# Placement of the window-index constant used to build target one-hot marks in the source and edge sweeps

A Trainium2 kernel in raw Bass, reviewed for correctness before it was run.

## The reference

~~~python
import numpy as np
import jax
import jax.numpy as jnp
def _softmax(x, axis=-1):
    return jax.nn.softmax(x, axis=axis)
def _gelu(x):
    return jax.nn.gelu(x, approximate=True)
def _silu(x):
    return jax.nn.silu(x)
def _sigmoid(x):
    return jax.nn.sigmoid(x)
def _layernorm(x, axis=-1, eps=1e-05):
    m = jnp.mean(x, axis=axis, keepdims=True)
    v = jnp.var(x, axis=axis, keepdims=True)
    return (x - m) / jnp.sqrt(v + eps)
def _scatter_add(tgt, idx, src, axis=0):
    return tgt.at[idx].add(src)
def _segment_sum(src, seg, n):
    return jax.ops.segment_sum(src, seg, n)
kernel_name = 'mk_gnn_resnorm_d4_gnn_r8_49c298'
def setup_inputs(seed: int=0):
    np.random.seed(seed)
    _w = jnp.asarray
    def _rec_inputs():
        import jax
        import jax.numpy as jnp
        _gk = jax.random.key(seed)
        x = -0.0005121 + 1.001 * jax.random.normal(jax.random.fold_in(_gk, 1), (12500, 32), jnp.float32)
        _s = jax.random.randint(jax.random.fold_in(_gk, 2), (200000,), 0, 12500, jnp.int32)
        _d = jax.random.randint(jax.random.fold_in(_gk, 3), (200000,), 0, 12500, jnp.int32)
        _loop = jnp.arange(12500, dtype=jnp.int32)
        src = jnp.concatenate([_s, _d, _loop])
        dst = jnp.concatenate([_d, _s, _loop])
        _o = jnp.argsort(dst, stable=True)
        src = src[_o]
        dst = dst[_o]
        edge_attr_32 = -8.16379e-05 + 0.999858 * jax.random.normal(jax.random.fold_in(_gk, 12), (412500, 32), jnp.float32)
        edge_weight = jax.random.uniform(jax.random.fold_in(_gk, 14), (412500,), jnp.float32, 0.0, 1)
        return (x, src, dst, edge_attr_32, edge_weight)
    x, src, dst, edge_attr_32, edge_weight = _rec_inputs()
    def _L0_gnn_setup():
        import jax, jax.numpy as jnp
        import numpy as np
        N_NODES = 12500
        N_EDGES = 200000
        D_FEAT = 32
        key = jax.random.key(seed)
        k1, k2, k3 = jax.random.split(key, 3)
        features = jax.random.normal(k1, (N_NODES, D_FEAT), dtype=jnp.float32)
        src = jax.random.randint(k2, (N_EDGES,), 0, N_NODES, dtype=jnp.int64)
        dst = jax.random.randint(k3, (N_EDGES,), 0, N_NODES, dtype=jnp.int64)
        return {'features': features, 'src': src, 'dst': dst}
    _L0_gnn_all = _L0_gnn_setup()
    _L0_gnn_in = {k: v for k, v in _L0_gnn_all.items() if k in ()}
    del _L0_gnn_all
    def _L1_gnn_setup():
        import jax, jax.numpy as jnp
        import numpy as np
        N_NODES = 12500
        N_EDGES = 400000
        D = 32
        N_LAYERS = 5
        def _gine_layer(x, edge_attr, src, dst, eps_l, W1_l, b1_l, W2_l, b2_l, n_nodes):
            msg = jax.nn.relu(x[src] + edge_attr)
            agg = jax.ops.segment_sum(msg, dst, num_segments=n_nodes)
            h = (1.0 + eps_l) * x + agg
            h = jax.nn.relu(h @ W1_l.T + b1_l)
            return h @ W2_l.T + b2_l
        key = jax.random.key(seed)
        ks = jax.random.split(key, 8)
        x = jax.random.normal(ks[0], (N_NODES, D), dtype=jnp.float32)
        edge_attr = jax.random.normal(ks[1], (N_EDGES, D), dtype=jnp.float32)
        edge_index = jax.random.randint(ks[2], (2, N_EDGES), 0, N_NODES, dtype=jnp.int64)
        eps = jnp.zeros((N_LAYERS,), dtype=jnp.float32)
        scale = 1.0 / np.sqrt(D)
        W1 = jax.random.normal(ks[3], (N_LAYERS, D, D), dtype=jnp.float32) * scale
        b1 = jax.random.normal(ks[4], (N_LAYERS, D), dtype=jnp.float32) * scale
        W2 = jax.random.normal(ks[5], (N_LAYERS, D, D), dtype=jnp.float32) * scale
        b2 = jax.random.normal(ks[6], (N_LAYERS, D), dtype=jnp.float32) * scale
        return {'x': x, 'edge_attr': edge_attr, 'eps': eps, 'W1': W1, 'b1': b1, 'W2': W2, 'b2': b2, 'edge_index': edge_index}
    _L1_gnn_all = _L1_gnn_setup()
    _L1_gnn_in = {k: v for k, v in _L1_gnn_all.items() if k in ('eps', 'W1', 'b1', 'W2', 'b2')}
    del _L1_gnn_all
    def _L2_gnn_setup():
        import jax, jax.numpy as jnp
        import numpy as np
        N_NODES = 12500
        N_EDGES = 200000
        F_IN = 32
        F_OUT = 32
        key = jax.random.key(seed)
        kx, kr, kc, kv, kw = jax.random.split(key, 5)
        x = jax.random.normal(kx, (N_NODES, F_IN), dtype=jnp.float32)
        rows = jnp.sort(jax.random.randint(kr, (N_EDGES,), 0, N_NODES, dtype=jnp.int64))
        cols = jax.random.randint(kc, (N_EDGES,), 0, N_NODES, dtype=jnp.int64)
        vals = jax.random.uniform(kv, (N_EDGES,), dtype=jnp.float32)
        weight = jax.random.normal(kw, (F_IN, F_OUT), dtype=jnp.float32) / np.sqrt(F_IN)
        return {'x': x, 'rows': rows, 'cols': cols, 'vals': vals, 'weight': weight}
    _L2_gnn_all = _L2_gnn_setup()
    _L2_gnn_in = {k: v for k, v in _L2_gnn_all.items() if k in ('weight',)}
    del _L2_gnn_all
    def _L3_gnn_setup():
        import jax, jax.numpy as jnp
        import numpy as np
        N_NODES = 12500
        N_EDGES = 250000
        C = 32
        key = jax.random.key(seed)
        k1, k2, k3, k4 = jax.random.split(key, 4)
        x = jax.random.normal(k1, (N_NODES, C), dtype=jnp.float32)
        edge_index = jax.random.randint(k2, (2, N_EDGES), 0, N_NODES, dtype=jnp.int64)
        initrange = 0.1
        w_src = jax.random.uniform(k3, (C,), dtype=jnp.float32, minval=-initrange, maxval=initrange)
        w_tgt = jax.random.uniform(k4, (C,), dtype=jnp.float32, minval=-initrange, maxval=initrange)
        gate_bias = jnp.zeros((1,), dtype=jnp.float32)
        return {'x': x, 'edge_index': edge_index, 'w_src': w_src, 'w_tgt': w_tgt, 'gate_bias': gate_bias}
    _L3_gnn_all = _L3_gnn_setup()
    _L3_gnn_in = {k: v for k, v in _L3_gnn_all.items() if k in ('w_src', 'w_tgt', 'gate_bias')}
    del _L3_gnn_all
    return {'x': x, 'src': src, 'dst': dst, 'edge_attr_32': edge_attr_32, 'edge_weight': edge_weight, 'L1_gnn_eps': _L1_gnn_in['eps'], 'L1_gnn_W1': _L1_gnn_in['W1'], 'L1_gnn_b1': _L1_gnn_in['b1'], 'L1_gnn_W2': _L1_gnn_in['W2'], 'L1_gnn_b2': _L1_gnn_in['b2'], 'L2_gnn_weight': _L2_gnn_in['weight'], 'L3_gnn_w_src': _L3_gnn_in['w_src'], 'L3_gnn_w_tgt': _L3_gnn_in['w_tgt'], 'L3_gnn_gate_bias': _L3_gnn_in['gate_bias']}
def reference(x, src, dst, edge_attr_32, edge_weight, L1_gnn_eps, L1_gnn_W1, L1_gnn_b1, L1_gnn_W2, L1_gnn_b2, L2_gnn_weight, L3_gnn_w_src, L3_gnn_w_tgt, L3_gnn_gate_bias):
    import jax
    import jax.numpy as jnp
    def _L0_gnn_ref(features, src, dst):
        import jax, jax.numpy as jnp
        import numpy as np
        N_NODES = 12500
        N_EDGES = 200000
        D_FEAT = 32
        messages = features[src]
        h = jax.ops.segment_sum(messages, dst, num_segments=N_NODES)
        return h
    def _L1_gnn_ref(x, edge_attr, eps, W1, b1, W2, b2, edge_index):
        import jax, jax.numpy as jnp
        import numpy as np
        N_NODES = 12500
        N_EDGES = 400000
        D = 32
        N_LAYERS = 5
        def _gine_layer(x, edge_attr, src, dst, eps_l, W1_l, b1_l, W2_l, b2_l, n_nodes):
            msg = jax.nn.relu(x[src] + edge_attr)
            agg = jax.ops.segment_sum(msg, dst, num_segments=n_nodes)
            h = (1.0 + eps_l) * x + agg
            h = jax.nn.relu(h @ W1_l.T + b1_l)
            return h @ W2_l.T + b2_l
        src = edge_index[0]
        dst = edge_index[1]
        n_nodes = x.shape[0]
        out = x
        for l in range(N_LAYERS):
            out = jax.nn.relu(_gine_layer(x, edge_attr, src, dst, eps[l], W1[l], b1[l], W2[l], b2[l], n_nodes))
        return out
    def _L2_gnn_ref(x, rows, cols, vals, weight):
        import jax, jax.numpy as jnp
        import numpy as np
        N_NODES = 12500
        N_EDGES = 200000
        F_IN = 32
        F_OUT = 32
        gathered = x[cols] * vals[:, None]
        z = jax.ops.segment_sum(gathered, rows, num_segments=x.shape[0])
        return z @ weight
    def _L3_gnn_ref(x, edge_index, w_src, w_tgt, gate_bias):
        import jax, jax.numpy as jnp
        import numpy as np
        N_NODES = 12500
        N_EDGES = 250000
        C = 32
        N = x.shape[0]
        src = edge_index[0]
        dst = edge_index[1]
        ones = jnp.ones(src.shape[0], dtype=x.dtype)
        deg = jax.ops.segment_sum(ones, src, num_segments=N)
        deg_inv_sqrt = jnp.where(deg > 0, deg ** (-0.5), 0.0)
        norm = deg_inv_sqrt[src] * deg_inv_sqrt[dst]
        x_j = x[src]
        x_i = x[dst]
        gate = jax.nn.sigmoid(x_j @ w_src + x_i @ w_tgt + gate_bias[0])
        msg = (norm * gate)[:, None] * x_j
        out = jax.ops.segment_sum(msg, dst, num_segments=N)
        return out
    edge_index = jnp.stack([src, dst])
    x = _layernorm(x + _L0_gnn_ref(x, src, dst), axis=-1)
    x = _layernorm(x + _L1_gnn_ref(x, edge_attr_32, L1_gnn_eps, L1_gnn_W1, L1_gnn_b1, L1_gnn_W2, L1_gnn_b2, edge_index), axis=-1)
    x = _layernorm(x + _L2_gnn_ref(x, src, dst, edge_weight, L2_gnn_weight), axis=-1)
    x = _layernorm(x + _L3_gnn_ref(x, edge_index, L3_gnn_w_src, L3_gnn_w_tgt, L3_gnn_gate_bias), axis=-1)
    return x
_drawn_inputs = setup_inputs
def setup_inputs(seed=0):
    import zlib
    import numpy as np
    out = dict(_drawn_inputs(seed))
    spreads = {'L1_gnn_eps': (0.0, 0.8)}
    factors = {'L1_gnn_b1': 8.0, 'L1_gnn_b2': 2.786, 'L3_gnn_w_src': 8.0, 'L3_gnn_w_tgt': 8.0}
    for name, (base, spread) in spreads.items():
        noise = np.random.default_rng([zlib.crc32(name.encode()), seed]).standard_normal(out[name].shape)
        drawn = base * np.exp(spread * noise) if base else spread * noise
        out[name] = jnp.asarray(drawn.astype(out[name].dtype))
    for name, factor in factors.items():
        out[name] = (out[name] * factor).astype(out[name].dtype)
    return out
~~~

## The kernel before

This version passed the check below.

Parts that the change does not touch are left out, as marked.

~~~python
from contextlib import ExitStack
import concourse.bass as bass
from concourse import mybir
F32 = mybir.dt.float32
BF16 = mybir.dt.bfloat16
F8 = mybir.dt.float8e4
I32 = mybir.dt.int32
ALU = mybir.AluOpType
ACT = mybir.ActivationFunctionType
X = mybir.AxisListType.X
P = 128
D = 32
G = 62
EC = P * G
HB = 98
NP = HB * P
BG = 14
BPC = HB // BG
SBG = 10
SBPC = -(-HB // SBG)
ROWS = P * HB
REC = D + 1
WIN = 256
YA = D + 1
BANK = 512
EPS = 1e-5
TILE = 125
QUAD = 4
FILLS = 16
RUN = 8
SPANS = ((0, 16), (16, 32), (32, 48), (48, 62))
BATCH = 8
# ... lines 33 to 56 left out
def build_program(nc, x, src, dst, edge_attr, edge_weight, eps, w1, b1, w2, b2, w_lin, w_src, w_tgt,
                  gate_bias, out):
    N = x.shape[0]
    E = src.shape[0]
    L = eps.shape[0]
    NCH = -(-E // EC)
    TURNS = NCH // 2
    BLOCKS = NCH * BPC
    SBLOCKS = NCH * SBPC
    FULL = (NCH - 1) * EC
    LAST_P = (E - FULL) // G
    LAST_G = (E - FULL) % G
    NT = NP + 2 * P
    QUADS = E // (QUAD * TILE)
    TILES = QUAD * QUADS
    REST = N - (P - 1) * HB
    assert NCH % 2 == 0 and x.shape[1] == D and 0 < REST <= HB
    assert 96 <= LAST_P < P - 1 and LAST_G > 0 and E % (QUAD * TILE) == 0
    slot_dram = [nc.dram_tensor(f"slot_table{c}", (ROWS + EC, REC), F32, kind="Internal").ap() for c in range(NCH)]
    row_dram = nc.dram_tensor("row_table", (NCH, 2, HB, P), BF16, kind="Internal").ap()
    near_dram = nc.dram_tensor("source_marks", (NCH, P, HB * P // 2), BF16, kind="Internal").ap()
    far_dram = nc.dram_tensor("target_marks", (NCH, BPC, P, BG * P), BF16, kind="Internal").ap()
    w_dram = nc.dram_tensor("slot_weight", (NCH, P, HB), F32, kind="Internal").ap()
    x2p_dram = nc.dram_tensor("x2_parts", (NT, 3 * D), BF16, kind="Internal").ap()
    bp_dram = nc.dram_tensor("target_parts", (NT, 4), BF16, kind="Internal").ap()
    t_dram = nc.dram_tensor("node_table", (NT, D), F32, kind="Internal").ap()
    y_dram = nc.dram_tensor("gated_table", (NT, D + 2), F32, kind="Internal").ap()
    z_dram = nc.dram_tensor("sum_table", (NT, REC), F32, kind="Internal").ap()
    with ExitStack() as ctx:
        def sb(name, shape, dt=F32, scope=ctx):
            return scope.enter_context(nc.sbuf_tensor(name, shape, dt))
        def sem(name):
            return ctx.enter_context(nc.semaphore(name))
        banks = ctx.enter_context(nc.psum_tensor("banks", [P, 8, BANK], F32))
# ... lines 91 to 94 left out
        part_col = sb("part_col", [P, 3])
        iota_d = sb("iota_d", [P, WIN, 2], BF16)
        iota_r = sb("iota_r", [P, P, 2], BF16)
        zeros = sb("zeros", [P, BG * REC // 2])
# ... lines 99 to 149 left out
        hot_t = sb("hot_t", [P, 2, BG * P], BF16, mid)
        hot_d = sb("hot_d", [P, 2, BG // 2, WIN, 2], BF16, mid)
        msg = sb("msg", [P, 2, BG, 3 * D], BF16, mid)
        total = sb("total", [P, 2, BG, D], F32, mid)
# ... lines 154 to 164 left out
        hot_td = sb("hot_td", [P, 2, 2, BG * P], BF16, late)
        hot_d3 = sb("hot_d3", [P, 2, BG // 2, WIN, 2], BF16, late)
        hot_s = hot_d3[:, :, :, 0:P, :]
        total3 = sb("total3", [P, 2, BG, D], F32, late)
# ... lines 169 to 200 left out
        class GeneralRoom:
            def __init__(self, words):
                at = [0]
                def take(n, dt=F32):
                    at[0] += n
                    piece = words[0:TILE, at[0] - n:at[0]]
                    return piece if dt is F32 else piece.bitcast(dt)
                self.ends = take(2 * QUAD, I32).rearrange("p (a j) -> p a j", a=2)
                self.attr = take(QUAD * D).rearrange("p (j f) -> p j f", f=D)
# ... lines 210 to 223 left out
        def far(bank, first, n):
            return banks[:, bank, first:first + n].bitcast(BF16).rearrange("p (h t) -> p h t", t=2)
        words_of = lambda tile: tile[:, :, :].rearrange("p h t -> p (h t)").bitcast(F32)
        far_d = far(5, 0, WIN)
        groups = [range(h, min(h + 4, HB)) for h in range(0, HB, 4)]
        made, numbered, edges_in, x_in, cleared = (sem("made"), sem("numbered"), sem("edges_in"),
# ... lines 230 to 332 left out
        def _(sp):
# ... lines 334 to 394 left out
            for number in range(2, NCH):
                c = Chunk(number // 2, number % 2)
                if number < NCH - 1:
                    load_recs(c)
                else:
                    sp.wait_ge(scattered[c.slot], 16 * G * c.turn)
                    load_last_recs(c)
# ... lines 402 to 445 left out
            def load_chunk(q, chunk, par):
                base = window_base(sp, chunk + 1)
                if q == 0:
                    sp.dma_start(x_win[:, par, :, :], x2p_dram[bass.ds(base, WIN), :].rearrange(
                        "(a p) f -> p a f", p=P)).then_inc(chunk_in[0][par], 16)
                    sp.dma_start(w_chunk[:, par, :], w_dram[bass.ds(chunk, 1), :, :].rearrange(
                        "c p h -> (c p) h")).then_inc(chunk_in[0][par], 16)
                else:
                    with nc.allow_non_contiguous_dma(reason="rows of four"):
                        sp.dma_start(b_win[:, par, :, :], bp_dram[bass.ds(base, WIN), :].rearrange(
                            "(a p) f -> p a f", p=P)).then_inc(chunk_in[1][par], 16)
            def fast():
# ... lines 458 to 535 left out
        def _(pool):
# ... lines 537 to 547 left out
            for tile, pattern, base, mult in (
                    (part_col[:, 0:1], [[0, 1]], 0, 1), (part_col[:, 1:2], [[0, 1]], 1, 1),
                    (part_col[:, 2:3], [[0, 1]], 1 + P, 1), (iota_h[:, :, :], [[1, HB], [0, 2]], 0, 0),
                    (iota_r[:, :, :], [[1, P], [0, 2]], 0, 0), (iota_d[:, :, :], [[1, WIN], [0, 2]], 1, 0), (edge_no[:, :], [[1, G]], 0, G)):
                pool.iota(tile, pattern=pattern, base=base, channel_multiplier=mult,
                          allow_small_or_imprecise_dtypes=True).then_inc(numbered, 1)
            def scatter_chunk(c, loads):
                pool.wait_ge(ranked, c.number + 1)
                pool.wait_ge(recs_in[c.slot], 16 * (len(SPANS) + 1) * c.turn + 16 * loads)
                if c.turn == 0:
                    pool.wait_ge(slots_zeroed[c.slot], 16)
                else:
                    pool.wait_ge(slots_zeroed[0], tables_zeroed((c.number - 2) // BATCH))
                pool.tensor_copy(idx_now[:, c.slot, :], idx[:, c.number, :]).then_inc(staged, 1)
# ... lines 562 to 571 left out
            for number in range(NCH):
                scatter_chunk(Chunk(number // 2, number % 2), 4 if number == NCH - 1 else len(SPANS) + 1)
            for slot in (0, 1):
                pool.wait_ge(scattered[slot], 16 * G * TURNS)
            def fast():
                pool.wait_ge(flagged, 1)
            def general():
# ... lines 579 to 582 left out
                for layer in range(4):
# ... lines 584 to 586 left out
                    if layer:
                        pool.wait_ge(stored[layer - 1], 48 if layer == 3 else 16)
                    pool.wait_ge(z_zeroed, 16 * (layer + 1))
                    with pool.Fori(0, QUADS) as t:
                        wait_alone(pool, ends_in[layer], 32 * t + 32)
                        for j in range(QUAD):
                            near = 1 if layer == 2 else 0
                            pool.indirect_dma_start(
                                out=gen.got[:, 0:cols], out_offset=None, in_=table,
# ... lines 596 to 613 left out
        def _(dve):
# ... lines 615 to 650 left out
            dve.drain().then_inc(base_made, 1)
            v.tensor_scalar(spread[:, :], spread[:, :], WIN - 0.5, None, ALU.is_ge)
            dve.wait_ge(base_spread, 1)
            v.tensor_copy(base_all[:, :], banks[:, 3, 0:NCH])
# ... lines 655 to 665 left out
                                iota_h[:, :, :].unsqueeze(1).to_broadcast([P, 31, HB, 2]), ALU.is_equal
                                ).then_inc(hot_h_made, 1)
            def rank_chunk(c):
                dve.wait_ge(prefix_copied, FILLS * c.number + FILLS + 4)
                mine = before[:, c.slot]
                for first, end in ((0, 10), (10, 20), (20, 31)):
                    v.tensor_tensor(mine[:, first:end], mine[:, first:end], hot_h[:, c.slot, first:end], ALU.mult)
                    dve.drain()
                dve.wait_ge(moved_done, c.number + 1)
                v.tensor_tensor(moved[:, 0], hot_h[:, c.slot], by_h(pairs(lo, c)), ALU.mult)
                dve.drain()
                v.tensor_tensor(mine[:, :, 0:49, :], mine[:, :, 0:49, :], mine[:, :, 49:98, :], ALU.add)
                dve.drain()
                v.tensor_tensor(mine[:, :, 0:24, :], mine[:, :, 0:24, :], mine[:, :, 25:49, :], ALU.add)
                dve.drain()
                v.tensor_reduce(rank[:, :, :], mine[:, :, 0:25, :].rearrange("p a h t -> p a t h"), X, ALU.add)
                dve.drain().then_inc(before_used, 1)
                flat = rank[:, :, :].rearrange("p a t -> p (a t)")
                v.tensor_copy(rank_bf[:, :, :], rank[:, :, :])
                v.tensor_tensor(most[:, :], most[:, :], flat, ALU.max)
                v.scalar_tensor_tensor(out=spot[:, :], in0=flat, scalar=float(HB),
                                       in1=hi[:, bass.ds(c.number, 1), :].rearrange("p c g -> p (c g)"),
                                       op0=ALU.mult, op1=ALU.add)
                dve.drain()
                v.scalar_tensor_tensor(out=spill[:, :], in0=spot[:, :], scalar=float(ROWS), in1=edge_no[:, :],
                                       op0=ALU.is_ge, op1=ALU.mult)
                dve.drain()
                v.scalar_tensor_tensor(out=idx[:, bass.ds(c.number, 1), :].rearrange("p c g -> p (c g)"),
                                       in0=spot[:, :], scalar=float(ROWS), in1=spill[:, :], op0=ALU.min, op1=ALU.add
                                       ).then_inc(ranked, 1)
                v.tensor_tensor(hot_r[:, :, :, :], rank_bf[:, :, :].unsqueeze(2).to_broadcast([P, 31, P, 2]),
                                iota_r[:, :, :].unsqueeze(1).to_broadcast([P, 31, P, 2]), ALU.is_equal)
                v.tensor_tensor(moved[:, 1], hot_h[:, c.slot], by_h(pairs(dl, c)), ALU.mult)
                dve.drain().then_inc(moved_made, 1)
            make_hot_h(Chunk(0, 0))
            for c, last in chunks(dve):
                if not last:
                    make_hot_h(Chunk(c.turn + c.slot, 1 - c.slot))
                rank_chunk(c)
            v.tensor_reduce(worst[:, 0:1], most[:, :], X, ALU.max)
            dve.drain()
            v.tensor_scalar(worst[:, 0:1], worst[:, 0:1], P - 0.5, None, ALU.is_ge)
            dve.drain().then_inc(worst_made, 1)
            dve.wait_ge(worst_summed, 1)
            v.tensor_scalar(flag[:, 0:1], banks[0:1, 7, 0:1], 1.0, None, ALU.min)
            dve.drain().then_inc(flagged, 1)
            def split(parts_of, rest):
                for q in range(3):
                    v.tensor_copy(parts_of(q), rest)
                    dve.drain()
                    if q < 2:
                        v.tensor_tensor(rest, rest, parts_of(q), ALU.subtract)
                        dve.drain()
            def nodes(layer, sums, fast):
                room = rooms[layer]
                if layer == 1:
                    v.memset(room.w1_row, 0.0).then_inc(params_cleared[1], 1)
                    v.memset(room.w2_row, 0.0).then_inc(params_cleared[1], 1)
                    dve.wait_ge(tabled, 1)
                    v.tensor_copy(room.wt.rearrange("f a g -> f (a g)"), banks[:, 7, 0:2 * P]).then_inc(tabled, 1)
                    v.tensor_scalar(room.scale, room.scale, 1.0, None, ALU.add)
                    if fast:
                        dve.wait_ge(turned[1], 1)
                    dve.drain()
                    v.scalar_tensor_tensor(out=room.hs, in0=xs[:, :, :], scalar=room.scale, in1=sums,
                                           op0=ALU.mult, op1=ALU.add)
                    dve.drain().then_inc(inner_made[1], 1)
                    for g, blocks in enumerate(groups):
                        dve.wait_ge(projected[1], g + 1)
                        n = len(blocks)
                        v.tensor_tensor(room.hs[:, blocks[0]:blocks[0] + n, :],
                                        room.b2_all.unsqueeze(1).to_broadcast([P, n, D]),
                                        banks[:, 4 + g % 4, 0:n * D].rearrange("p (b f) -> p b f", f=D), ALU.add
                                        ).then_inc(evacuated[1], 1)
                    dve.drain()
                    v.scalar_tensor_tensor(out=xs[:, :, :], in0=room.hs, scalar=0.0, in1=xs[:, :, :],
                                           op0=ALU.max, op1=ALU.add)
                if layer == 2:
                    v.memset(room.wt, 0.0).then_inc(params_cleared[2], 1)
                    v.tensor_scalar(stat[:, :], deg[:, :], 1.0, None, ALU.min)
                    v.tensor_scalar(dis[:, :], deg[:, :], 1.0, None, ALU.max)
                    dve.drain().then_inc(deg_made, 1)
                    dve.sem_inc(inner_made[2], 1)
                    dve.wait_ge(deg_rooted, 1)
                    v.reciprocal(dis[:, :], dis[:, :])
                    dve.drain()
                    v.tensor_tensor(dis[:, :], dis[:, :], stat[:, :], ALU.mult)
                    for g, blocks in enumerate(groups):
                        dve.wait_ge(projected[2], g + 1)
                        rows = xs[:, blocks[0]:blocks[-1] + 1, :]
                        v.tensor_tensor(rows, rows, banks[:, 4 + g % 4, 0:len(blocks) * D].rearrange(
                            "p (b f) -> p b f", f=D), ALU.add).then_inc(evacuated[2], 1)
                if layer == 3:
                    if fast:
                        dve.wait_ge(turned[3], 1)
                    v.tensor_tensor(room.hs, across(dis[:, :]), sums, ALU.mult)
                    dve.drain()
                    v.tensor_tensor(xs[:, :, :], xs[:, :, :], room.hs, ALU.add)
                if layer == 0:
                    if fast:
                        dve.wait_ge(turned[0], 1)
                    v.tensor_tensor(xs[:, :, :], xs[:, :, :], sums, ALU.add)
                dve.drain()
                v.tensor_reduce(stat[:, :], xs[:, :, :], X, ALU.add)
                dve.drain()
                v.tensor_scalar(stat[:, :], stat[:, :], 1.0 / D, None, ALU.mult)
                dve.drain()
                v.tensor_tensor(xs[:, :, :], xs[:, :, :], across(stat[:, :]), ALU.subtract)
                dve.drain()
                v.tensor_tensor(room.tmp, xs[:, :, :], xs[:, :, :], ALU.mult)
                dve.drain()
                v.tensor_reduce(stat[:, :], room.tmp, X, ALU.add).then_inc(centred[layer], 1)
                dve.wait_ge(rooted[layer], 1)
                v.reciprocal(stat[:, :], stat[:, :])
                dve.drain()
                v.tensor_tensor(xs[:, :, :], xs[:, :, :], across(stat[:, :]), ALU.mult)
                dve.drain()
                if layer < 2 and fast:
                    v.tensor_copy(room.hs, xs[:, :, :])
                    if layer == 0:
                        v.memset(agg[:, :], 0.0)
                    dve.drain()
                    split(lambda q: parts[:, :, q, :], room.hs)
                if layer == 2:
                    dve.wait_ge(params_in[2], 16 * 7)
                    v.tensor_tensor(room.tmp, xs[:, :, :], along(room.vec_src), ALU.mult)
                    dve.drain()
                    v.tensor_reduce(room.a, room.tmp, X, ALU.add)
                    dve.drain()
                    v.tensor_tensor(room.tmp, xs[:, :, :], along(room.vec_tgt), ALU.mult)
                    v.tensor_tensor(room.hs, xs[:, :, :], across(dis[:, :]), ALU.mult)
                    dve.drain()
                    v.tensor_reduce(room.b, room.tmp, X, ALU.add)
                    dve.drain()
                    v.tensor_scalar(room.b, room.b, room.bias, None, ALU.add)
                    dve.drain()
                    if fast:
                        v.tensor_copy(room.b_left, room.b)
                        v.memset(room.b_parts, 0.0)
                        v.memset(agg3[:, :], 0.0)
                        dve.drain()
                        split(lambda q: parts3[:, :, q, 0:D], room.hs)
                        split(lambda q: parts3[:, :, q, D], room.a)
                        split(lambda q: room.b_parts[:, :, q], room.b_left)
                dve.drain().then_inc(ready[layer], 1)
            def make_hot_d(q, blk, hot):
                dve.wait_ge(summed[q], blk.number + 1)
                half = blk.n // 2
                ids = lodl[:, bass.ds(blk.chunk, 1), HB + blk.h0:HB + blk.h0 + blk.n].rearrange(
                    "p c (a t) -> p (c a) t", t=2)
                steps = far_d if q == 1 else iota_d[:, :, :]
                v.tensor_tensor(hot[:, blk.slot, 0:half], ids.unsqueeze(2).to_broadcast([P, half, WIN, 2]),
                                steps.unsqueeze(1).to_broadcast([P, half, WIN, 2]), ALU.is_equal
                                ).then_inc(hot_d_made[q], 1)
            def make_hot_t(q, blk):
                dve.wait_ge(lo_in[blk.b], 16 * blk.chunk + (16 + 16 * NCH * q))
                dve.wait_ge(gathered[q], blk.number + 1)
                if q == 1:
                    dve.wait_ge(near_kept, blk.number + 1)
                v.tensor_scalar(hot_t[:, blk.slot, 0:blk.n * P], lo_bc[:, blk.across], part_col[:, 0:1], None,
                                ALU.is_equal).then_inc(hot_t_made[q], 1)
            def make_hot_td(q, blk):
                dve.wait_ge(dl_in[blk.b], 16 * blk.chunk + (16 + 16 * NCH * (q - 2)))
                dve.wait_ge(gathered[q], blk.number + 1)
                dve.wait_ge(far_kept, 2 * blk.number + 2)
                for k in (0, 1):
                    v.tensor_scalar(hot_td[:, blk.slot, k, :], dl_bc[:, blk.across], part_col[:, 1 + k:2 + k], None,
                                    ALU.is_equal).then_inc(hot_t_made[q], 1)
            def add_sums(q, table, before_chunk, par, seen):
                dve.wait_ge(summed[q], seen)
                base = window_base(dve, before_chunk)
                dve.drain()
                nodes_of = table[0:3 * D, bass.ds(base, WIN)]
                v.tensor_tensor(nodes_of, nodes_of, banks[0:3 * D, 6 + par, 0:WIN], ALU.add).then_inc(added[q], 1)
            def start_sweep(q):
                if q != 2:
                    dve.sem_inc(added[q], 1)
            def sum_sources():
                start_sweep(0)
                first = SourceBlock(0, 0)
                make_hot_t(0, first)
                make_hot_t(0, first.ahead(1))
                for blk, more in source_sweep(dve):
                    if more >= 2:
                        make_hot_t(0, blk.ahead(2))
                    make_hot_d(0, blk, hot_d)
                    if blk.b == 1:
                        add_sums(0, agg, blk.chunk, 1 - blk.par, blk.number + 1)
                add_sums(0, agg, NCH, 1, SBLOCKS + 2)
                dve.drain().then_inc(added[0], 1)
            def sum_edges():
                start_sweep(1)
                v.tensor_copy(banks[:, 5, 0:WIN], words_of(iota_d))
                dve.drain()
                def take(blk):
                    dve.wait_ge(gathered[1], blk.number + 3)
                    dve.wait_ge(rec_back[blk.b], 16 * blk.chunk + 16)
                    v.tensor_tensor(total[:, blk.slot], banks[:, blk.slot, 0:BG * D].rearrange(
                        "p (g f) -> p g f", f=D), rec_in[:, blk.b, :, 0:D], ALU.add).then_inc(taken[1], 1)
                first = Block(0, 0)
                make_hot_t(1, first)
                make_hot_t(1, first.ahead(1))
                take(first)
                for blk, more in sweep(dve):
                    if more >= 1:
                        take(blk.ahead(1))
                    dve.wait_ge(first_made[1], blk.number + 1)
                    part = lambda q: msg[:, blk.slot, :, q * D:(q + 1) * D]
                    v.scalar_tensor_tensor(out=left[:, blk.slot], in0=total[:, blk.slot], scalar=0.0, in1=part(0),
                                           op0=ALU.max, op1=ALU.subtract).then_inc(rest_made[1], 1)
                    if more >= 2:
                        make_hot_t(1, blk.ahead(2))
                    make_hot_d(1, blk, hot_d)
                    if blk.b == 1:
                        add_sums(1, agg, blk.chunk, 1 - blk.par, blk.number + 1)
                    dve.wait_ge(second_made[1], blk.number + 1)
                    v.tensor_tensor(part(2), left[:, blk.slot], part(1), ALU.subtract).then_inc(msg_made[1], 1)
                add_sums(1, agg, NCH, 1, BLOCKS + 2)
                dve.drain().then_inc(added[1], 1)
            def sum_targets():
                def take(blk):
                    dve.wait_ge(gathered[2], blk.number + 3)
                    dve.wait_ge(chunk_in[0][blk.par], 32 * blk.turn + 32)
                    v.tensor_tensor(total3[:, blk.slot], banks[:, 7, 0:BG * D].rearrange("p (g f) -> p g f", f=D),
                                    w_chunk[:, blk.par, blk.h0:blk.h0 + BG].unsqueeze(2).to_broadcast([P, BG, D]),
                                    ALU.mult).then_inc(taken[2], 1)
                first = Block(0, 0)
                make_hot_td(2, first)
                make_hot_td(2, first.ahead(1))
                take(first)
                make_hot_td(2, first.ahead(2))
                for blk, more in sweep(dve):
                    if more >= 1:
                        take(blk.ahead(1))
                    dve.wait_ge(first_made[2], blk.number + 1)
                    v.tensor_tensor(left3[:, blk.slot], total3[:, blk.slot], msg_z[:, blk.slot, :, 0:D], ALU.subtract
                                    ).then_inc(rest_made[2], 1)
                    if more >= 3:
                        make_hot_td(2, blk.ahead(3))
                    make_hot_s(blk)
                    dve.wait_ge(second_made[2], blk.number + 1)
                    v.tensor_tensor(msg_z[:, blk.slot, :, 2 * D + 1:3 * D + 1], left3[:, blk.slot],
                                    msg_z[:, blk.slot, :, D + 1:2 * D + 1], ALU.subtract).then_inc(msg_made[2], 1)
                dve.wait_ge(summed[2], BLOCKS + 2)
                z = banks[:, 0:BPC, 0:BG * REC].rearrange("p c (g f) -> p c g f", f=REC)
                v.tensor_copy(rooms[2].hs.rearrange("p (c g) f -> p c g f", g=BG), z[:, :, :, 0:D])
                v.tensor_copy(deg[:, :].rearrange("p (c g) -> p c g", g=BG), z[:, :, :, D])
                dve.drain()
            def make_hot_s(blk):
                dve.wait_ge(summed[2], blk.number + 1)
                ids = lodl[:, bass.ds(blk.chunk, 1), blk.h0:blk.h0 + BG].rearrange("p c (a t) -> p (c a) t", t=2)
                v.tensor_tensor(hot_s[:, blk.slot], ids.unsqueeze(2).to_broadcast([P, BG // 2, P, 2]),
                                iota_r[:, :, :].unsqueeze(1).to_broadcast([P, BG // 2, P, 2]), ALU.is_equal
                                ).then_inc(hot_d_made[2], 1)
                v.tensor_scalar(msg_z[:, blk.slot, :, D],
                                lodl[:, bass.ds(blk.chunk, 1), HB + blk.h0:HB + blk.h0 + BG].rearrange(
                                    "p c g -> p (c g)"), 0.5, None, ALU.is_ge).then_inc(hot_d_made[2], 1)
            def sum_gated():
                start_sweep(3)
                def found(blk):
                    return banks[:, blk.slot, 0:BG * 36].rearrange("p (g f) -> p g f", f=36)
                def make_logits(blk):
                    dve.wait_ge(gathered[3], blk.number + 3)
                    v.tensor_reduce(logit[:, blk.slot, :], found(blk)[:, :, D:36], X, ALU.add
                                    ).then_inc(logits_made, 1)
                def take(blk):
                    dve.wait_ge(gated, blk.number + 1)
                    v.tensor_tensor(total3[:, blk.slot], found(blk)[:, :, 0:D],
                                    gate[:, blk.slot, :].unsqueeze(2).to_broadcast([P, BG, D]), ALU.mult
                                    ).then_inc(taken[3], 1)
                first = Block(0, 0)
                make_logits(first)
                take(first)
                make_logits(first.ahead(1))
                for blk, more in sweep(dve):
                    if more >= 1:
                        take(blk.ahead(1))
                    dve.wait_ge(first_made[3], blk.number + 1)
                    part = lambda q: msg3[:, blk.slot, :, q * D:(q + 1) * D]
                    v.tensor_tensor(left3[:, blk.slot], total3[:, blk.slot], part(0), ALU.subtract
                                    ).then_inc(rest_made[3], 1)
                    if more >= 2:
                        make_logits(blk.ahead(2))
                    make_hot_d(3, blk, hot_d3)
                    if blk.b == 1:
                        add_sums(3, agg3, blk.chunk, 1 - blk.par, blk.number + 1)
                    dve.wait_ge(second_made[3], blk.number + 1)
                    v.tensor_tensor(part(2), left3[:, blk.slot], part(1), ALU.subtract).then_inc(msg_made[3], 1)
                add_sums(3, agg3, NCH, 1, BLOCKS + 2)
                dve.drain().then_inc(added[3], 1)
            def fast():
                dve.wait_ge(moved_done, NCH + 1)
                for slot in (0, 1):
                    dve.wait_ge(rows_out[slot], 16 * (TURNS + 1))
                dve.wait_ge(x_in, 32)
                v.tensor_copy(room01.hs, xs[:, :, :])
                v.memset(agg[:, :], 0.0)
                dve.drain()
                split(lambda q: parts[:, :, q, :], room01.hs)
                dve.drain().then_inc(parts_made, 1)
                sum_sources()
                nodes(0, grid, True)
                sum_edges()
                nodes(1, grid, True)
                sum_targets()
                nodes(2, rooms[2].hs, True)
                sum_gated()
                nodes(3, grid, True)
            def general():
                dve.wait_ge(moved_done, NCH + 1)
                for slot in (0, 1):
                    dve.wait_ge(rows_out[slot], 16 * (TURNS + 1))
                dve.wait_ge(x_in, 32)
                dve.wait_ge(gen_ready, 2)
                v.memset(gen.msg, 1.0)
                back = 0
                for layer in range(4):
                    half, past = layer // 2, 16 * QUADS * (layer % 2)
                    key = 0 if layer == 2 else 1
                    with dve.Fori(0, QUADS) as t:
                        for j in range(QUAD):
                            number = QUAD * t + (TILES * layer + j)
                            if j == 0:
                                dve.wait_ge(ends_in[layer], 32 * t + 32)
                                if layer in (1, 2):
                                    dve.wait_ge(extra_in, 16 * t + (16 * QUADS * (layer - 1) + 16))
                            v.tensor_copy(gen.key, gen.ends[:, key, j:j + 1])
                            dve.drain()
                            v.tensor_scalar(gen.wide, ones[0:TILE, 0:TILE], gen.key, None, ALU.mult)
                            dve.drain().then_inc(keys_made, 1)
                            dve.wait_ge(keys_turned, number + 1)
                            v.tensor_scalar(gen.same, banks[0:TILE, 0, 0:TILE], gen.key, None, ALU.is_equal)
                            dve.drain()
                            v.tensor_tensor(gen.wide, gen.same, gen.lower, ALU.mult)
                            v.tensor_tensor(gen.moved, gen.dump, gen.key, ALU.subtract)
                            dve.drain()
                            v.tensor_reduce(gen.count, gen.wide, X, ALU.max)
                            dve.drain()
                            v.tensor_tensor(gen.moved, gen.moved, gen.count, ALU.mult)
                            dve.drain()
                            dve.wait_ge(rows_got[half][j], 16 * t + (past + 16))
                            v.tensor_tensor(gen.target, gen.moved, gen.key, ALU.add)
                            if layer == 0:
                                v.tensor_copy(gen.msg[:, 0:D], gen.got[:, 0:D])
# ... lines 1010 to 1025 left out
                            dve.drain().then_inc(totals_made, 1)
                    back += 32 if layer == 2 else 16
                    dve.wait_ge(z_back, back)
                    nodes(layer, rooms[layer].hs, False)
            fast_or_general(dve, fast, general)
        @block.scalar
        def _(act):
# ... lines 1033 to 1041 left out
            def copy_prefixes(c):
# ... lines 1043 to 1045 left out
                for k in range(FILLS):
                    n = 2 if k < FILLS - 1 else 1
                    act.wait_ge(prefixed, FILLS * c.number + k + 1)
                    s.copy(before[:, c.slot, 2 * k:2 * k + n, :, :].rearrange("p a h t -> p a t h"),
# ... lines 1050 to 1234 left out
        def _(pe):
# ... lines 1236 to 1248 left out
            def count_before(c):
# ... lines 1250 to 1254 left out
                for k in range(FILLS):
                    if k == 0:
                        pe.wait_ge(group_copied, c.number + 1)
                    pe.wait_ge(prefix_copied, FILLS * c.number + k + 1)
                    for j in range(4 if k < FILLS - 1 else 2):
                        g = 4 * k + j
                        sums = banks[:, 1 + k % 4, j * HB:(j + 1) * HB]
# ... lines 1262 to 1292 left out
            def nodes(layer):
                room = rooms[layer]
                if layer == 1:
# ... lines 1296 to 1298 left out
                    pe.wait_ge(tabled, 2)
                else:
                    pe.wait_ge(params_in[2], 16 * 7)
                pe.wait_ge(inner_made[layer], 1)
# ... lines 1303 to 1307 left out
                def project(g):
                    if layer == 1:
                        pe.wait_ge(rectified, g + 1)
                    if g >= 4:
                        pe.wait_ge(evacuated[layer], g - 3)
                    rows = room.inner2 if layer == 1 else room.inner
                    m = len(groups[g]) * D
                    t.matmul(banks[:, 4 + g % 4, 0:m], rows[0:m, g % 2, :],
                             room.wt[0:m, 1 if layer == 1 else 0, 0:m], start=True, stop=True
                             ).then_inc(projected[layer], 1)
                turn(0)
                for g in range(len(groups)):
# ... lines 1320 to 1322 left out
                    if layer == 1:
# ... lines 1324 to 1326 left out
                        if g >= 1:
                            project(g - 1)
                    else:
                        project(g)
                if layer == 1:
                    project(len(groups) - 1)
            null = zeros[:, :].bitcast(BF16)
            def start_sums(q):
                t.matmul(banks[0:3 * D, 7, 0:WIN], null[0:1, 0:3 * D], null[0:1, 0:WIN], start=True, stop=True
                         ).then_inc(summed[q], 2)
            def slots_of(blk, g):
# ... lines 1338 to 1340 left out
            def sum_block(q, blk, rows, hot):
# ... lines 1342 to 1344 left out
                for g in range(blk.n):
                    mm = t.matmul(banks[0:3 * D, 6 + blk.par, 0:WIN], rows[:, blk.slot, g, :],
                                  hot[:, blk.slot, g // 2, :, g % 2], start=(blk.b == 0 and g == 0),
                                  stop=(blk.b == blk.per_chunk - 1 and g == blk.n - 1))
# ... lines 1349 to 1471 left out
_INS = ["x", "src", "dst", "edge_attr_32", "edge_weight", "L1_gnn_eps", "L1_gnn_W1", "L1_gnn_b1",
        "L1_gnn_W2", "L1_gnn_b2", "L2_gnn_weight", "L3_gnn_w_src", "L3_gnn_w_tgt", "L3_gnn_gate_bias"]
def kernel(**inputs):
# ... lines 1475 to 1479 left out
    for name in _INS:
        a = np.ascontiguousarray(inputs[name])
        arrays[name] = a
        args.append(nc.dram_tensor(name, a.shape, mybir.dt.from_np(a.dtype), kind="ExternalInput").ap())
    n, d = inputs["x"].shape
    args.append(nc.dram_tensor("out", (n, d), F32, kind="ExternalOutput").ap())
# ... lines 1486 to 1489 left out
~~~

## The change

The change makes the first sweep build its target marks the way the edge sweep does. `make_hot_d` compares slot ids with a copy of `iota_d` held in PSUM bank 5 (`far_d`) instead of the SBUF tile, so that operand no longer comes from SBUF. The copy into bank 5 is made once, at the head of `sum_sources`, and both sweeps 0 and 1 read it. Sweep 3 keeps reading `iota_d` from SBUF.

~~~diff
--- before.py
+++ after.py
@@ -812,9 +812,9 @@
                 dve.wait_ge(summed[q], blk.number + 1)
                 half = blk.n // 2
                 ids = lodl[:, bass.ds(blk.chunk, 1), HB + blk.h0:HB + blk.h0 + blk.n].rearrange(
                     "p c (a t) -> p (c a) t", t=2)
-                steps = far_d if q == 1 else iota_d[:, :, :]
+                steps = iota_d[:, :, :] if q == 3 else far_d
                 v.tensor_tensor(hot[:, blk.slot, 0:half], ids.unsqueeze(2).to_broadcast([P, half, WIN, 2]),
                                 steps.unsqueeze(1).to_broadcast([P, half, WIN, 2]), ALU.is_equal
                                 ).then_inc(hot_d_made[q], 1)
             def make_hot_t(q, blk):
@@ -841,8 +841,10 @@
                 if q != 2:
                     dve.sem_inc(added[q], 1)
             def sum_sources():
                 start_sweep(0)
+                v.tensor_copy(banks[:, 5, 0:WIN], words_of(iota_d))
+                dve.drain()
                 first = SourceBlock(0, 0)
                 make_hot_t(0, first)
                 make_hot_t(0, first.ahead(1))
                 for blk, more in source_sweep(dve):
@@ -854,10 +856,8 @@
                 add_sums(0, agg, NCH, 1, SBLOCKS + 2)
                 dve.drain().then_inc(added[0], 1)
             def sum_edges():
                 start_sweep(1)
-                v.tensor_copy(banks[:, 5, 0:WIN], words_of(iota_d))
-                dve.drain()
                 def take(blk):
                     dve.wait_ge(gathered[1], blk.number + 3)
                     dve.wait_ge(rec_back[blk.b], 16 * blk.chunk + 16)
                     v.tensor_tensor(total[:, blk.slot], banks[:, blk.slot, 0:BG * D].rearrange(
~~~

## The check

The check is the build for the chip, then a run in the instruction-level simulator with its race detector on. The run must end, and the outputs must be finite and agree with the reference within bounds. The ways it can end:

A. it passes
B. a data race: two accesses to the same memory (SBUF, PSUM or DRAM) that nothing orders, a PSUM bank conflict among them
C. a semaphore race: a wait that different increments can meet, or an increment or clear that is not ordered with a wait and can change what the wait sees
D. deadlock or hang: instructions wait on each other for ever, whether the build finds the cycle, the simulator stops, or the run times out
E. NaN or inf turns up in an output or on the way
F. wrong values: finite, but they differ from the reference by more than the check allows
G. a read of memory that was never written or still holds another tile's data, or an access out of bounds
H. the build refuses the kernel: no space, an operand or instruction that the hardware rules do not allow, or a check of the builder such as low-precision accumulation
I. the chip stops the program with an error

## The review, before the run

**Lifetime of bank 5, the riskiest point.** `far_d = far(5, 0, WIN)` is columns 0 to 255 of PSUM bank 5, seen as 512 bf16 values. Before the change, `sum_edges` wrote it immediately before its own sweep. Now the only write is at the head of `sum_sources`, and the fast path then runs `sum_sources()`, `nodes(0, grid, True)`, `sum_edges()`. The constant must therefore survive `nodes(0)`.

`nodes(0)` waits `turned[0]` and adds `sums`, which is `grid`, to `xs[:, :, :]` in one instruction. `xs` holds HB × D = 98 × 32 = 3136 fp32 values per partition. `agg` is feature-major (`table[0:3 * D, ...]`), so TensorE must turn it to node-major, and the Trainium skill's PSUM page says TensorE can write only PSUM.

`grid` is defined in omitted lines. If it is the PSUM result, 3136 / 512 = 6.125, so it needs seven of the eight banks. Laid out from bank 0, its words 2560 to 3071 are bank 5. Any run of seven consecutive banks includes bank 5.

Other code fits this layout. In `nodes(1)` the turned weights sit apart in `banks[:, 7, 0:2 * P]`. `sum_targets` also spreads 98 blocks over `banks[:, 0:BPC, ...]`, that is banks 0 to 6.

On that reading, `make_hot_d(1, ...)` compares ids with halves of fp32 neighbour sums. Nearly every comparison is false, so the marks are nearly all zero and the second sweep adds almost nothing to `agg`. The GINE layer then computes about `(1 + eps) * x` without its roughly 33 messages per node. Later layernorms do not undo that.

**Race or wrong value.** The last `make_hot_d(0)` precedes `dve.drain().then_inc(added[0], 1)`, which the turn presumably awaits. VectorE waits `turned[0]` before continuing. The overwrite is then ordered on both sides, so the race detector would see nothing.

**Bank use inside sweep 0.** The sums use banks 6 and 7 (`6 + blk.par`). A source block appears to be 10 × 96 = 960 words, which is two banks. Two slots give four banks and leave 5 free. A third slot would reach bank 5 and race with VectorE's reads. The two-deep `hot_t` and `msg` suggest two slots, but the gather code is omitted.

**First write of bank 5.** `fast()` waits `moved_done` at NCH + 1 and both `rows_out` counts before `sum_sources`. Ranking work on PE and ACT should be finished by then. The copy is followed by `dve.drain()` before the first `make_hot_d`. Safe as far as shown.

**Semaphores.** No increment or wait moves. `start_sweep(0)` and `start_sweep(1)` still each give one `added`. `hot_d_made[q]` still rises once per block: 520 blocks in sweep 0 (52 × 10) and 364 in sweep 1 (52 × 7). No new deadlock.

**Shapes and dtypes.** `far_d` is [P, 256, 2], the same as `iota_d`, and broadcasts over `half` of 5 or 4 in sweep 0 and 7 in sweep 1. The fp32 copy carries whole words into PSUM, and that form passed before. One PSUM tensor input per VectorE instruction is allowed. Marks 1 to 256 are exact in bf16.

**Other sweeps.** Sweep 2 does not call `make_hot_d`. Sweep 3 uses SBUF `iota_d`, so the bank 4 to 7 projections in `nodes(1)` and `nodes(2)` do not matter to it. The general path is untouched.

**NaN.** Low halves of fp32 sums read as bf16 can be NaN patterns, about 1 in 256. `is_equal` still yields 0 or 1, so outputs should stay finite unless operands themselves are checked.

**Least trust.** The missing refill of bank 5 between `nodes(0, grid, True)` and the first `make_hot_d(1, blk, hot_d)`.

Chances: A 8%, B 12%, C 1%, D 1%, E 7%, F 68%, G 2%, H 1%, I 0%.

Forecast: F.

## The result

The version produced NaN or inf.

~~~text
NonfiniteError: banks has 875 nan elements, 0.19073486328125%
~~~

## The repair

A later version passed the same check. Against the failing version:

~~~diff
--- before.py
+++ after.py
@@ -851,18 +851,20 @@
                     if more >= 2:
                         make_hot_t(0, blk.ahead(2))
                     make_hot_d(0, blk, hot_d)
                     if blk.b == 1:
                         add_sums(0, agg, blk.chunk, 1 - blk.par, blk.number + 1)
                 add_sums(0, agg, NCH, 1, SBLOCKS + 2)
                 dve.drain().then_inc(added[0], 1)
             def sum_edges():
                 start_sweep(1)
+                v.tensor_copy(banks[:, 5, 0:WIN], words_of(iota_d))
+                dve.drain()
                 def take(blk):
                     dve.wait_ge(gathered[1], blk.number + 3)
                     dve.wait_ge(rec_back[blk.b], 16 * blk.chunk + 16)
                     v.tensor_tensor(total[:, blk.slot], banks[:, blk.slot, 0:BG * D].rearrange(
                         "p (g f) -> p g f", f=D), rec_in[:, blk.b, :, 0:D], ALU.add).then_inc(taken[1], 1)
                 first = Block(0, 0)
                 make_hot_t(1, first)
                 make_hot_t(1, first.ahead(1))
                 take(first)
~~~

## Why

**The fault.** After the change, bank 5 is filled once, at the head of `sum_sources`, by `v.tensor_copy(banks[:, 5, 0:WIN], words_of(iota_d))`. The copy that stood at the head of `sum_edges` is gone. Yet `make_hot_d` still reads `far_d` when `q == 1`, through `steps = iota_d[:, :, :] if q == 3 else far_d`. Between the two sweeps the fast path runs `nodes(0, grid, True)`, and by then bank 5 no longer holds the constant.

**What the message counts.** The figure 875 at 0.19073486328125 % means a view of 458752 elements. Over 128 partitions that is 3584 each, or 7 × 256 × 2. This is the broadcast operand in `make_hot_d`, `steps.unsqueeze(1).to_broadcast([P, half, WIN, 2])`, with `half` = 7.

Blocks of BG = 14 slots give `half` = 7, and that is sweep 1. Sweep 0 has blocks of 10 or 8 slots, so its `half` is 5 or 4. Sweep 3 does not read `far_d`. Neither the 3136 words of the node sums nor the 7 × 14 × 33 = 3234 of `z` gives 3584. Seven whole banks of 512 words would also give 3584, but no printed line reads them so. On the printed code the failing read is therefore a `make_hot_d(1, blk, hot_d)`.

**Where the NaNs come from.** The same bank data is repeated seven times, so 875 / 7 = 125 distinct bf16 values are NaN. `far_d` is 256 fp32 words per partition seen as pairs of bf16, which gives 32768 low halves.

The low half of an ordinary fp32 number is nearly arbitrary bits. It is a bf16 NaN when its exponent bits are all ones and its mantissa is not zero, with a chance of 1/256 × 127/128. That predicts about 127, and 125 were found. So the bank held finite fp32 results, read as bf16. It was neither unwritten memory nor a NaN made by arithmetic.

**Who overwrote it.** Node-major sums for `nodes(0)` need HB × D = 98 × 32 = 3136 fp32 words per partition. That is more than six banks of 512, and any seven consecutive banks of eight include bank 5. If `grid` starts at bank 0, bank 5 holds its words 2560 to 3071. The definition of `grid` and the TensorE lines that turn the sums are not printed, so the exact writing instruction is inferred.

**The repair.** The two lines put back after `start_sweep(1)`, the copy and its `dve.drain()`, refill bank 5 after `nodes(0)` has consumed its sums and before sweep 1's first read. This is a cure: the passing run compares values with the reference.

The repair leaves alone the copy in `sum_sources` and the choice of `steps`. So using `far_d` in sweep 0 passes this check, and bank 5 is intact for all of sweep 0's reads. The overwrite falls after them and before the restored copy.

The first trip of sweep 1 already reads spoiled data.

## On a chip

The harm would be real. Nothing shown makes a chip check an operand for NaN, so sweep 1 would compare slot ids with leftover fp32 sums, build nearly empty target marks and, if a comparison with NaN yields 0 or 1, return finite wrong values without an error. This rests on the code and was not run on a chip.

## The review in hindsight

The review named the cause, and even the place: "The missing refill of bank 5 between `nodes(0, grid, True)` and the first `make_hot_d(1, blk, hot_d)`." It chose F, and the result was E.

The step that went wrong is "`is_equal` still yields 0 or 1, so outputs should stay finite unless operands themselves are checked." It named the exception that decided the run and then gave it little weight, although E covers NaN "on the way", and the comparison of outputs comes only at the end of the run.

Its own rate, "about 1 in 256", was never multiplied out. Over 128 partitions × 256 low halves it gives about 128 distinct NaNs in the bank's data. The first spoiled read was then almost certain to contain some, so NaN came before any wrong output. The review gave E only 7 %.

## What to carry to other kernels

When a constant kept in PSUM is filled once instead of once per phase, list every use of that bank between the fill and the last read, and multiply out how many words each phase needs.

When stale data would be read through a narrower type, work out what the bit patterns become: the low halves of fp32 numbers whose low bits are nearly arbitrary, read as bf16, are NaN about once in 256. A simulator that checks operands stops there, before any wrong value reaches the output.

The element count in such a message, divided by the partitions, can identify the operand and the phase.
